# A change to a kernel

A Trainium2 kernel in Tile. Each change is traced through the code before it is run; then its result is given, and at the end why.

## The inputs

From the reference program:

~~~python
kernel_name = 'mk_seq_postln_d1_jaxref_r4_66ff6c'
~~~

The reference program's inputs, by name, type and shape:

~~~text
L0_attn_hidden_states: float32 [1, 2048, 512]
L0_attn_w_qa: float32 [384, 512]
L0_attn_q_a_ln_w: float32 [384]
L0_attn_w_qb: float32 [3072, 384]
L0_attn_w_kva: float32 [192, 512]
L0_attn_kv_a_ln_w: float32 [128]
L0_attn_w_kvb: float32 [4096, 128]
L0_attn_w_o: float32 [512, 2048]
L0_ffn_weight: float32 [512, 512]
L0_ffn_scale_weight: float32 [512]
L0_ffn_bias: float32 [512]
~~~

## The kernel

This version passes the check below.

~~~python
import math
from contextlib import ExitStack
import concourse.bass as bass
import concourse.tile as tile
from concourse import mybir
from concourse._compat import with_exitstack
from concourse.masks import make_identity
F16 = mybir.dt.float16
BF16 = mybir.dt.bfloat16
F32 = mybir.dt.float32
F32R = mybir.dt.float32r
AF = mybir.ActivationFunctionType
ALU = mybir.AluOpType
AX = mybir.AxisListType
PSUM = bass.MemoryType.PSUM
DRAM = bass.MemoryType.DRAM
P = 128
S = 2048
HID = 512
H = 16
LT = 3
KT = 4
NB = 4
QB = 512
NPAIR = H // 2
SM_SCALE = 192 ** -0.5
V_UP = 1024.0
P_UP = 16384.0
NEG = -1.0e30
def chunks(nk):
    if nk <= 512:
        return [[(0, max(nk, 256))]]
    if nk <= 1024:
        return [[(0, nk // 2), (nk // 2, nk // 2)]]
    if nk == 1152:
        return [[(0, 384), (384, 384)], [(768, 384)]]
    r = nk - 1024
    if r <= 512:
        return [[(0, 512), (512, 512)], [(1024, r)]]
    return [[(0, 512), (512, 512)], [(1024, r // 2), (1024 + r // 2, r // 2)]]
@with_exitstack
def mla_block(ctx: ExitStack, tc: tile.TileContext, a, out):
    nc = tc.nc
    dram = ctx.enter_context(tc.tile_pool(name="dram", bufs=1, space=DRAM))
    const = ctx.enter_context(tc.tile_pool(name="const", bufs=1))
    small = ctx.enter_context(tc.tile_pool(name="small", bufs=6))
    def move(queue, dst, src):
        queue.dma_start(dst.bitcast(F32), src.bitcast(F32))
    def split(ps, h, l, scale=None):
        if scale is None:
            nc.scalar.activation(h, ps, AF.Copy)
            nc.vector.tensor_tensor(l, ps, h.bitcast(F32), ALU.subtract)
        else:
            nc.scalar.activation(h, ps, AF.Copy, scale=scale)
            nc.vector.scalar_tensor_tensor(l, ps, scale, h.bitcast(F32), ALU.mult, ALU.subtract)
    cq_d = [dram.tile([P, 2, LT, QB], F32R, name=f"cq_d{b}") for b in range(NB)]
    wq_d = [dram.tile([P, 2, LT, 512], F32R, name=f"wq_d{g}") for g in range(4)]
    wpe_d = [dram.tile([P, 2, LT, 256], F32R, name=f"wpe_d{g}") for g in range(4)]
    wvo_d = [dram.tile([P, 2, 2, HID], F32R, name=f"wvo_d{p}") for p in range(NPAIR)]
    pe_d = [dram.tile([2, 2, P, QB], F32R, name=f"pe_d{g}") for g in range(2)]
    ot_d = [[dram.tile([P, 4, 256], F32, name=f"ot_d{b}_{p}") for p in range(NPAIR)] for b in range(NB)]
    ident = const.tile([P, P], F32, name="ident")
    make_identity(nc, ident)
    identb = const.tile([P, P], BF16, name="identb")
    nc.vector.tensor_copy(identb, ident)
    maskb = const.tile([P, P], BF16, name="maskb")
    nc.gpsimd.dma_start(maskb, a["mask"])
    ones = const.tile([P, 1], F32, name="ones")
    nhalf = const.tile([P, 4], F32, name="nhalf")
    nc.vector.memset(nhalf, -0.5)
    nc.scalar.activation(ones, nhalf[:, 0:1], AF.Copy, scale=-2.0)
    qln = const.tile([P, LT], F32, name="qln")
    nc.scalar.dma_start(qln, a["qln"])
    kvln = const.tile([P, 1], F32, name="kvln")
    nc.scalar.dma_start(kvln, a["kvln"])
    kvln_o = const.tile([P, 1], F32, name="kvln_o")
    nc.vector.tensor_scalar_mul(kvln_o, kvln, 1.0 / (V_UP * P_UP))
    rq = const.tile([P, S // P], F32, name="rq")
    ctx_kv = ctx.enter_context(ExitStack())
    kv = ctx_kv.enter_context(tc.tile_pool(name="kv", bufs=1))
    Kn = kv.tile([P, 2, S], F32R, name="Kn")
    Kp = kv.tile([P, 2, S], F32R, name="Kp")
    V = [kv.tile([P, 2, 4, P], F16, name=f"V{b}") for b in range(NB)]
    with tc.tile_pool(name="ps_w", bufs=1, space=PSUM) as ps_w:
        ramp = V[3][:, 0].rearrange("p t d -> p (t d)")
        nc.vector.memset(ramp, 0.0)
        idle = ps_w.tile([P, 512], F32, name="idle")
        for _ in range(10):
            nc.tensor.matmul(idle, ramp[:, :P], ramp, start=True, stop=True)
    blk = ctx.enter_context(tc.tile_pool(name="blk", bufs=2, side="right"))
    ctx_p = ctx.enter_context(ExitStack())
    prj = ctx_p.enter_context(tc.tile_pool(name="prj", bufs=1, side="right"))
    psum = {}
    ctx_a = ctx.enter_context(ExitStack())
    psum["m"] = ctx_a.enter_context(tc.tile_pool(name="ps_m0", bufs=4, space=PSUM, side="right"))
    psum["s"] = ctx_a.enter_context(tc.tile_pool(name="ps_s0", bufs=2, space=PSUM))
    blk0 = ctx_a.enter_context(tc.tile_pool(name="blk0", bufs=2))
    pa = ctx_a.enter_context(tc.tile_pool(name="pa", bufs=1))
    pa2 = ctx_a.enter_context(tc.tile_pool(name="pa2", bufs=2))
    def split_tile(raw, n, name, step):
        h = pa.tile([P, KT, n], F32R, name=f"{name}_h")
        l = pa.tile([P, KT, n], F32R, name=f"{name}_l")
        for i in range(0, KT, step):
            split(raw[:, i : i + step], h[:, i : i + step], l[:, i : i + step])
        return h, l
    def weights_q(g, direct=None):
        if direct is None:
            wk = pa.tile([P, 4, P], F32, tag="wk", name=f"wk{g}")
            nc.scalar.dma_start(wk, a["wk"][:, 4 * g : 4 * g + 4])
        else:
            wk = direct[2]
        for lt in range(LT):
            sc = qln[:, lt : lt + 1]
            if direct is None:
                raw = pa2.tile([P, 256], F32, tag="wraw", name=f"rpe{g}_{lt}", bufs=4)
                nc.scalar.dma_start(raw, a["wpe"][:, lt, g])
            else:
                raw = direct[4][:, lt]
            if direct is None:
                to = pa2.tile([P, 2, 256], F32R, tag="st", name=f"wpst{g}_{lt}")
            else:
                to = direct[1][:, :, lt]
            split(raw, to[:, 0], to[:, 1], sc)
            move(nc.sync, wpe_d[g][:, :, lt], to)
        for lt in range(LT):
            sc = qln[:, lt : lt + 1]
            if direct is None:
                raw = pa2.tile([P, 4, P], F32, tag="wraw", name=f"wqb{g}_{lt}", bufs=4)
                nc.scalar.dma_start(raw, a["wqb"][g, :, lt])
            else:
                raw = direct[3][:, lt]
            ps = psum["m"].tile([P, 512], F32, tag="m", name=f"ps_wq{g}_{lt}")
            for j in range(4):
                nc.tensor.matmul(ps[:, j * P : (j + 1) * P], raw[:, j, :], wk[:, j, :], start=True, stop=True)
            st = pa2.tile([P, 2, 512], F32R, tag="st", name=f"wst{g}_{lt}")
            if direct is None:
                split(ps, st[:, 0], st[:, 1], sc)
                move(nc.sync, wq_d[g][:, :, lt], st)
            else:
                to = direct[0][:, :, lt]
                split(ps[:, :256], to[:, 0], to[:, 1], sc)
                split(ps[:, 256:], st[:, 0, 256:], st[:, 1, 256:], sc)
                move(nc.sync, wq_d[g][:, :, lt, :256], to)
                move(nc.sync, wq_d[g][:, :, lt, 256:], st[:, :, 256:])
            yield
    def weights_o(pool):
        def load(h):
            wv = pool.tile([P, P], F32, tag="wv", name=f"wv{h}")
            state["queue"].dma_start(wv, a["wv"][:, h])
            wo = pool.tile([P, HID], F32, tag="wo", name=f"wo{h}")
            state["queue"].dma_start(wo, a["wo"][:, h])
            return wv, wo
        raw = load(0)
        for h in range(H):
            wv, wo = raw
            if h + 1 < H:
                raw = load(h + 1)
            ps = psum["m"].tile([P, 512], F32, tag="m", name=f"ps_wo{h}")
            nc.tensor.matmul(ps, wv, wo, start=True, stop=True)
            st = pool.tile([P, 2, HID], F32R, tag="st", name=f"wost{h}", bufs=1)
            split(ps, st[:, 0], st[:, 1], kvln_o)
            put_off(wvo_d[h // 2][:, :, h % 2].bitcast(F32), st.bitcast(F32))
            yield
    def rsqrt(dst, ms, n, eps):
        t = small.tile([P, 4], F32, tag="rs", name="rs_t")
        nc.gpsimd.tensor_scalar_add(t[:, :n], ms, eps)
        nc.gpsimd.tensor_tensor(dst, t[:, :n], nhalf[:, :n], ALU.pow)
    def project_x(hb, wkv, wqa, direct=None, raws=None):
        b, o = hb // 2, (hb % 2) * 256
        half = slice(o, o + 256)
        xh = pa2.tile([P, KT, 256], F32R, tag="xh", name=f"xh{hb}")
        xl = pa2.tile([P, KT, 256], F32R, tag="xl", name=f"xl{hb}")
        for kt in range(0, KT, 2):
            if raws is None:
                xr = pa2.tile([P, 2, 256], F32, tag="wraw", name=f"xr{hb}_{kt}", bufs=4)
                nc.scalar.dma_start(xr, a["xT"][hb, :, kt : kt + 2])
            else:
                xr = raws[:, kt : kt + 2]
            split(xr, xh[:, kt : kt + 2], xl[:, kt : kt + 2])
        csk = pa.tile([P, 2, 2, 64], F32, tag="csk", name=f"csk{hb}")
        nc.scalar.dma_start(csk, a["csk"][hb])
        yield
        flip = []
        for i in range(2):
            ps = psum["m"].tile([P, 512], F32, tag="m", name=f"ps_kv{hb}_{i}")
            cols = slice(i * P, (i + 1) * P)
            n = 0
            for kt in range(KT):
                for x_, w_ in ((xh, wkv[0]), (xh, wkv[1]), (xl, wkv[0])):
                    nc.tensor.matmul(ps[:, :256], x_[:, kt, cols], w_[:, kt, :], start=n == 0, stop=n == 11)
                    n += 1
            junk = pa2.tile([P, P], F32, tag="junk", name="junk")
            ms = small.tile([P, 1], F32, tag="ms", name="ms")
            nc.scalar.activation(junk, ps[:, :P], AF.Square, scale=P ** -0.5, accum_out=ms)
            rot = pa2.tile([P, 2, 64], F32, tag="rot", name="rot")
            nc.vector.tensor_tensor(
                rot, ps[:, P:256].rearrange("p (a d) -> p a d", a=2), csk[:, i], ALU.mult
            )
            rk = small.tile([P, 2], F32, tag="rk", name="rk")
            rsqrt(rk[:, 0:1], ms, 1, 1e-6)
            nk = pa2.tile([P, P], F32, tag="nk", name="nk")
            nc.vector.tensor_scalar(nk, ps[:, :P], rk[:, 0:1], None, ALU.mult)
            kp = pa2.tile([P, 2, 64], F32, tag="kp", name="kp")
            for d in range(2):
                nc.gpsimd.tensor_tensor(kp[:, d, :], rot[:, 0, :], rot[:, 1, :], ALU.add)
            t = 2 * (hb % 2) + i
            vh, vl = V[b][:, 0, t, :], V[b][:, 1, t, :]
            nc.scalar.activation(vh, nk, AF.Copy, scale=V_UP)
            nc.vector.scalar_tensor_tensor(vl, nk, V_UP, vh, ALU.mult, ALU.subtract)
            flip.append((nk, kp))
            if i:
                query_norms()
            yield
        acc = pa2.tile([P, 256], F32, tag="acc", name=f"acc{hb}")
        for lt in range(LT):
            ps = psum["m"].tile([P, 512], F32, tag="m", name=f"ps_cq{hb}_{lt}")
            n = 0
            for kt in range(KT):
                for w_, x_ in ((wqa[0], xh), (wqa[0], xl), (wqa[1], xh)):
                    nc.tensor.matmul(
                        ps[:, :256], w_[:, kt, lt * P : (lt + 1) * P], x_[:, kt, :], start=n == 0, stop=n == 11
                    )
                    n += 1
            if direct is None:
                st = pa2.tile([P, 2, 256], F32R, tag="st", name=f"cqst{hb}_{lt}")
                split(ps[:, :256], st[:, 0], st[:, 1])
                move(nc.sync, cq_d[b][:, :, lt, half], st)
            else:
                split(ps[:, :256], direct[:, 0, lt, half], direct[:, 1, lt, half])
            sq = pa2.tile([P, 256], F32, tag="sq", bufs=1, name=f"sq{hb}_{lt}") if lt else acc
            nc.scalar.activation(sq, ps[:, :256], AF.Square, scale=(LT * P) ** -0.5)
            if lt:
                nc.vector.tensor_tensor(acc, acc, sq, ALU.add)
            if lt == 1:
                pt = psum["m"].tile([P, 2, 2, P], F32, tag="m", name=f"ps_kt{hb}")
                for i, (nk, kp) in enumerate(flip):
                    nc.tensor.transpose(pt[:, 0, i, :], nk, ident)
                    nc.tensor.transpose(pt[:, 1, i, :], kp.rearrange("p a d -> p (a d)"), ident)
                cols = slice(hb * 256, (hb + 1) * 256)
                for k_, K in ((0, Kn), (1, Kp)):
                    split(pt[:, k_].rearrange("p a c -> p (a c)"), K[:, 0, cols], K[:, 1, cols])
            yield
        norms.append((hb, acc))
    norms = []
    def query_norms():
        while norms:
            hb, acc = norms.pop()
            ps = psum["m"].tile([P, 512], F32, tag="m", name=f"ps_rq{hb}")
            for t in range(2):
                nc.tensor.matmul(ps[:, t : t + 1], acc[:, t * P : (t + 1) * P], ones, start=True, stop=True)
            msq = small.tile([P, 2], F32, tag="msq", name="msq")
            nc.vector.tensor_copy(msq, ps[:, :2])
            rc = rq[:, 2 * hb : 2 * hb + 2]
            rsqrt(rc, msq, 2, 1e-6)
            nc.gpsimd.tensor_scalar_mul(rc, rc, SM_SCALE)
    state = {"queue": nc.gpsimd}
    later = []
    def put_off(dst, src, n=0):
        if state["queue"] is nc.gpsimd:
            nc.gpsimd.dma_start(dst, src)
        else:
            later.append([n, dst, src])
    def put_in(all=False):
        kept = []
        for n, dst, src in later:
            if n == 0 or all:
                nc.sync.dma_start(dst, src)
            else:
                kept.append([n - 1, dst, src])
        later[:] = kept
    def load_block(b):
        if b == NB:
            return
        cq = prj.tile([P, 2, LT, QB], F32R, tag="cq", name=f"cq{b}")
        if b:
            move(state["queue"], cq, cq_d[b])
        cs = prj.tile([P, 2, QB], F32, tag="cs", name=f"cs{b}")
        (state["queue"] if b else nc.sync).dma_start(cs, a["csq"][b])
        state["cq"], state["cs"] = cq, cs
    def load_wq(b, p):
        if b == NB:
            return
        w = state["wq", b, p] = prj.tile([P, 2, LT, 256], F32R, tag="wq", name=f"wq{b}_{p}")
        c0 = (p % 2) * 256
        move(state["queue"], w, wq_d[p // 2][:, :, :, c0 : c0 + 256])
    def load_wpe(b, g):
        if b == NB:
            return
        w = state["wpe", b, g] = prj.tile([P, 2, LT, 256], F32R, tag="wpe", name=f"wpe{b}_{g}")
        move(state["queue"], w, wpe_d[g])
    def project_pe(b, g, direct=None):
        if direct is None and ("wpe", b, g) not in state:
            load_wpe(b, g)
        w = state.pop(("wpe", b, g)) if direct is None else direct
        cq, cs = state["cq"], state["cs"]
        prod = prj.tile([P, 2, 2, QB], F32, tag="prod", name=f"prod{b}_{g}")
        for x in range(2):
            ps = psum["m"].tile([P, QB], F32, tag="m", name=f"ps_pe{b}_{g}_{x}")
            n = 0
            for lt in range(LT):
                for i, k in ((0, 0), (0, 1), (1, 0)):
                    nc.tensor.matmul(
                        ps, w[:, i, lt, x * P : (x + 1) * P], cq[:, k, lt, :], start=n == 0, stop=n == 8
                    )
                    n += 1
            for k in range(2):
                nc.vector.tensor_tensor(prod[:, k, x, :], ps, cs[:, k ^ x, :], ALU.mult)
            if x:
                if b or g == 3:
                    load_wpe(*((b, g + 1) if g < 3 else (b + 1, 0)))
            yield
        rp, tp = prod[:, 0], prod[:, 1]
        eng = nc.vector if (b, g) == (0, 0) else nc.gpsimd
        eng.tensor_tensor(rp[:, 0, :], rp[:, 0, :], rp[:, 1, :], ALU.subtract)
        eng.tensor_tensor(rp[:, 1, :], tp[:, 0, :], tp[:, 1, :], ALU.add)
        ph = prj.tile([P, 2, QB], F32R, tag="ph", name=f"ph{b}_{g}")
        pl = tp.bitcast(F32R)
        nc.scalar.activation(ph, rp, AF.Copy)
        if b:
            nc.vector.tensor_tensor(pl, rp, ph.bitcast(F32), ALU.subtract)
        pe = blk.tile([P, 4, QB], F32R, tag="pe", name=f"pe{b}_{g}")
        if b == 0 or (b, g) == (1, 0):
            for j in range(4):
                q = slice(32 * j, 32 * j + 32)
                for x in range(2):
                    nc.scalar.activation(pe[32 * x : 32 * x + 32, j, :], rp[q, x, :], AF.Copy)
                    (nc.gpsimd if (b, g) == (0, 0) and j % 2 else nc.vector).tensor_tensor(
                        pe[64 + 32 * x : 96 + 32 * x, j, :], rp[q, x, :], ph[q, x, :].bitcast(F32), ALU.subtract
                    )
        else:
            for i, src in enumerate((ph, pl)):
                put_off(pe_d[g % 2][i].rearrange("x p n -> p x n").bitcast(F32), src.bitcast(F32))
            for i in range(2):
                for x in range(2):
                    r0 = 64 * i + 32 * x
                    put_off(
                        pe[r0 : r0 + 32].bitcast(F32),
                        pe_d[g % 2][i, x].rearrange("(j r) n -> r j n", j=4).bitcast(F32),
                        1,
                    )
        state["pe", b, g] = pe
    def project_nope(b, p, direct=None):
        if direct is None and ("wq", b, p) not in state:
            load_wq(b, p)
        w = state.pop(("wq", b, p)) if direct is None else direct
        cq = state["cq"]
        qn = blk.tile([P, 2, 2, QB], F32R, tag="qn", name=f"qn{b}_{p}")
        for j in range(2):
            ps = psum["m"].tile([P, QB], F32, tag="m", name=f"ps_qn{b}_{p}_{j}")
            n = 0
            for lt in range(LT):
                for i, k in ((0, 0), (0, 1), (1, 0)):
                    nc.tensor.matmul(
                        ps, w[:, i, lt, j * P : (j + 1) * P], cq[:, k, lt, :], start=n == 0, stop=n == 8
                    )
                    n += 1
            split(ps, qn[:, 0, j, :], qn[:, 1, j, :], kvln)
            if j == 1:
                state["qn", b, p] = qn
                if b or p == NPAIR - 1:
                    load_wq(*((b, p + 1) if p + 1 < NPAIR else (b + 1, 0)))
                if p == NPAIR - 1:
                    load_block(b + 1)
            yield
    def project(b, p):
        if p % 2 == 0:
            yield from project_pe(b, p // 2)
        yield from project_nope(b, p)
    def score(ps, c0, w, b, p, j, qt, masked):
        qs = slice(qt * P, (qt + 1) * P)
        qn = state["qn", b, p]
        pe = state["pe", b, p // 2]
        qh, ql = qn[:, 0, j, qs], qn[:, 1, j, qs]
        qp = pe[:, 2 * (p % 2) + j, qs]
        by_product = b == 0 or b == 3 and j == 0
        ops = [(qh, Kn, 0), (qh, Kn, 1), (ql, Kn, 0), (qp, Kp, 0), (qp, Kp, 1)]
        n = 0
        for lhs, K, i in ops:
            nc.tensor.matmul(ps[:, :w], lhs, K[:, i, c0 : c0 + w], start=n == 0, stop=n == 4)
            if n == 1 and masked is not None and by_product:
                nc.tensor.matmul(ps[:, masked : masked + P], identb, maskb, start=False, stop=False)
            n += 1
        if masked is not None and not by_product:
            dg = ps[:, masked : masked + P]
            nc.vector.tensor_tensor(dg, dg, maskb, ALU.add)
    def head_scores(pool, b, p, j, qt, nk, prev):
        t = 4 * b + qt
        r = rq[:, t : t + 1]
        cks = chunks(nk)
        nt = len(cks)
        neg = small.tile([P, 2], F32, tag="neg", name="neg")
        tiles = []
        for ti, ck in enumerate(cks):
            if b == 2 and ti == 1:
                ps = psum["t"].tile([P, 1, 512], F32, tag="t", name=f"s{b}_{p}_{qt}_{j}_{ti}", bufs=2)
            else:
                ps = psum["s"].tile(
                    [P, 2, 512], F32, tag="s", name=f"s{b}_{p}_{qt}_{j}_{ti}", bufs=2 if b == 2 else 3
                )
            w = ck[0][1]
            for ci, (c0, w) in enumerate(ck):
                d = nk - P - c0
                score(ps[:, ci, :], c0, w, b, p, j, qt, d if 0 <= d < w else None)
            v = ps[:, : len(ck), :w]
            if ti == nt - 1 == 0:
                next(prev, None)
            nc.vector.tensor_reduce(neg[:, ti : ti + 1], v, axis=AX.XY, op=ALU.max, negate=True)
            tiles.append((v, ck[0][0], len(ck), w))
            if ti < nt - 1:
                next(prev, None)
                next(prev, None)
        bias = small.tile([P, 1], F32, tag="bias", name="bias")
        if nt == 1:
            nc.vector.tensor_scalar(bias, neg[:, 0:1], r, None, ALU.mult)
        else:
            nc.vector.tensor_scalar(bias, neg[:, 0:1], neg[:, 1:2], r, ALU.min, ALU.mult)
        for _ in prev:
            pass
        pr = pool.tile([P, nk], F32, tag="pr", name=f"pr{b}_{p}_{qt}_{j}")
        sums = small.tile([P, 2], F32, tag="sums", name="sums")
        for ti, (v, c0, n, w) in enumerate(tiles):
            nc.scalar.activation(
                pr[:, c0 : c0 + n * w].rearrange("p (a c) -> p a c", a=n),
                v,
                AF.Exp,
                bias=bias,
                scale=r,
                accum_out=sums[:, ti : ti + 1],
            )
        inv = small.tile([P, 1], F32, tag="inv", name="inv")
        if nt == 1:
            nc.vector.tensor_scalar(inv, sums[:, 0:1], 1.0 / P_UP, None, ALU.mult)
        else:
            nc.vector.tensor_scalar(inv, sums[:, 0:1], sums[:, 1:2], 1.0 / P_UP, ALU.add, ALU.mult)
        nc.vector.reciprocal(inv, inv)
        return pr, inv
    def head_probs(pool, b, p, j, qt, nk, PT, pr, inv):
        hl = pool.tile([P, 2, nk], F16, tag="hl", name=f"hl{b}_{p}_{qt}_{j}")
        step = nk if nk <= 1024 else nk // 2
        cuts = [slice(c, c + step) for c in range(0, nk, step)]
        for c in cuts:
            nc.scalar.activation(hl[:, 0, c], pr[:, c], AF.Copy, scale=inv)
        yield
        for c in cuts:
            nc.vector.scalar_tensor_tensor(hl[:, 1, c], pr[:, c], inv, hl[:, 0, c], ALU.mult, ALU.subtract)
            if c != cuts[-1]:
                yield
        n2 = 2 * nk
        nc.sync.dma_start_transpose(
            PT[:, j * n2 : (j + 1) * n2].rearrange("p (k q) -> p k q", q=P), hl.rearrange("p a c -> p (a c)")
        )
        put_in()
    def pair_scores(pool, b, p, qt, nk):
        t = 4 * b + qt
        r = rq[:, t : t + 1]
        w = max(nk, 256)
        ps = psum["s"].tile([P, 2, 512], F32, tag="s", name=f"s{b}_{p}_{qt}")
        for j in range(2):
            score(ps[:, j, :], 0, w, b, p, j, qt, nk - P)
        neg = small.tile([P, 2], F32, tag="neg", name="neg")
        nc.vector.tensor_reduce(neg, ps[:, :, :nk], axis=AX.X, op=ALU.max, negate=True)
        bias = small.tile([P, 2], F32, tag="bias", name="bias")
        nc.vector.tensor_scalar(bias, neg, r, None, ALU.mult)
        pr = pool.tile([P, 2, nk], F32, tag="pr", name=f"pr{b}_{p}_{qt}")
        sums = small.tile([P, 2], F32, tag="sums", name="sums")
        for j in range(2):
            nc.scalar.activation(
                pr[:, j, :], ps[:, j, :nk], AF.Exp, bias=bias[:, j : j + 1], scale=r, accum_out=sums[:, j : j + 1]
            )
        inv = small.tile([P, 2], F32, tag="inv", name="inv")
        nc.vector.tensor_scalar(inv, sums, 1.0 / P_UP, None, ALU.mult)
        nc.vector.reciprocal(inv, inv)
        return pr, inv
    def pair_probs(pool, b, p, qt, nk, PT, pr, inv):
        hl = pool.tile([P, 2, 2, nk], F16, tag="hl", name=f"hl{b}_{p}_{qt}")
        for j in range(2):
            iv = inv[:, j : j + 1]
            nc.scalar.activation(hl[:, j, 0, :], pr[:, j, :], AF.Copy, scale=iv)
            nc.vector.scalar_tensor_tensor(hl[:, j, 1, :], pr[:, j, :], iv, hl[:, j, 0, :], ALU.mult, ALU.subtract)
        nc.sync.dma_start_transpose(
            PT[:, : 4 * nk].rearrange("p (k q) -> p k q", q=P), hl.rearrange("p j a c -> p (j a c)")
        )
        yield
    def values(b, p, qt, nk, PT):
        kts = nk // P
        v = PT[:, : 4 * nk].rearrange("p (j a k q) -> p j a k q", j=2, a=2, k=kts)
        ps = psum["m"].tile([P, 512], F32, tag="m", name=f"o{b}_{p}_{qt}")
        n = 0
        for k in range(kts):
            if k == kts // 2:
                yield
            vt = V[k // 4]
            for i, l in ((0, 0), (0, 1), (1, 0)):
                nc.tensor.matmul(
                    ps[:, :256], vt[:, i, k % 4, :], v[:, :, l, k, :], start=n == 0, stop=n == 3 * kts - 1
                )
                n += 1
        ot = blk.tile([P, 256], F32, tag="ot", name=f"ot{b}_{p}_{qt}")
        nc.scalar.activation(ot, ps[:, :256], AF.Copy)
        put_off(ot_d[b][p][:, qt, :], ot)
        yield
    fillers = []
    def fill(n=1):
        while n > 0 and fillers:
            try:
                next(fillers[0])
                n -= 1
            except StopIteration:
                fillers.pop(0)
    def drain():
        while fillers:
            fill()
    wkv_r = blk.tile([P, KT, 256], F32, tag="pe", name="wkv_r")
    wqa_r = blk.tile([P, KT, LT * P], F32, tag="pe", name="wqa_r")
    x_r = [blk.tile([P, KT, 256], F32, tag="qn", name=f"x_r{hb}") for hb in range(2)]
    wqb_r = prj.tile([P, LT, 4, P], F32, tag="prod", name="wqb_r")
    wpe_r = prj.tile([P, LT, 256], F32, tag="ph", name="wpe_r")
    wk0 = pa.tile([P, 4, P], F32, tag="wk", name="wk0")
    for kt in range(0, KT, 2):
        nc.sync.dma_start(x_r[0][:, kt : kt + 2], a["xT"][0, :, kt : kt + 2])
        nc.sync.dma_start(wkv_r[:, kt : kt + 2], a["wkv"][:, kt : kt + 2])
    for kt in range(0, KT, 2):
        nc.sync.dma_start(wqa_r[:, kt : kt + 2], a["wqa"][:, kt : kt + 2])
    nc.sync.dma_start(x_r[1], a["xT"][1])
    nc.sync.dma_start(wk0, a["wk"][:, 0:4])
    nc.sync.dma_start(wqb_r, a["wqb"][0])
    nc.sync.dma_start(wpe_r, a["wpe"][:, :, 0])
    load_block(0)
    wpe0 = prj.tile([P, 2, LT, 256], F32R, tag="wpe", name="wpe0_0")
    wq0 = prj.tile([P, 2, LT, 256], F32R, tag="wq", name="wq0_0")
    wkv = split_tile(wkv_r, 256, "wkv", 2)
    wqa = split_tile(wqa_r, LT * P, "wqa", 1)
    for hb in range(2):
        for _ in project_x(hb, wkv, wqa, state["cq"], x_r[hb]):
            pass
    for _ in weights_q(0, (wq0, wpe0, wk0, wqb_r, wpe_r)):
        pass
    query_norms()
    for _ in project_nope(0, 0, wq0):
        pass
    for _ in project_pe(0, 0, wpe0):
        pass
    for _ in weights_q(1):
        pass
    def rest_of_x():
        for i in range(2, 8):
            yield from project_x(i, wkv, wqa)
        query_norms()
    def rest_of_w():
        for g in range(2, 4):
            yield from weights_q(g)
    side = [rest_of_x(), rest_of_w()]
    probs, vals = [], []
    def flush():
        while probs:
            for _ in probs.pop():
                pass
    def units(pool, ring, b):
        lag = min(ring.shape[1] // (2048 * (b + 1)) - 1, 3)
        for p in range(NPAIR):
            put_in(True)
            if p + 1 < NPAIR:
                fillers.append(project(b, p + 1))
            elif b + 1 < NB:
                fillers.append(project(b + 1, 0))
            if b == NB - 1 and p == NPAIR - 1:
                ctx_p.close()
                state["pcr"] = ctx.enter_context(tc.tile_pool(name="pcr", bufs=2, side="right", reuse_waits="tile"))
            for qt in range(4):
                nk = (4 * b + qt + 1) * P
                if (b, p, qt) == (0, NPAIR - 1, 3):
                    s0, PT = -4 * nk, prj.tile([P, 4 * nk], F16, tag="prod", name="carry")
                else:
                    s0 = room(2048 * (b + 1), ring.shape[1])
                    PT = ring[:, s0 : s0 + 4 * nk]
                vg = values(b, p, qt, nk, PT)
                if nk <= 512:
                    pi = pair_scores(pool, b, p, qt, nk)
                    flush()
                    probs.append(pair_probs(pool, b, p, qt, nk, PT, *pi))
                    fill()
                    next(side[0], None)
                    if p and qt % 2:
                        next(side[1], None)
                    if qt % 2:
                        next(side[0], None)
                    run_values(lag)
                    run_values(lag)
                else:
                    for j in range(2):
                        prev = probs.pop() if probs else iter(())
                        pi = head_scores(pool, b, p, j, qt, nk, prev)
                        probs.append(head_probs(pool, b, p, j, qt, nk, PT, *pi))
                        if b == 2 and j == 0 and qt % 2:
                            next(side[0])
                        early = b == 1 and p + 1 < NPAIR
                        if j != early or qt == 0 and (early or b == 2 and p > 0):
                            fill()
                        run_values(lag)
                vals.append([vg, 0, s0, s0 + 4 * nk])
            drain()
    def half_values():
        next(vals[0][0])
        vals[0][1] += 1
        if vals[0][1] == 2:
            vals.pop(0)
    def run_values(depth):
        for _ in range(1 + len(vals) - depth):
            half_values()
    def room(n, size):
        while True:
            for c in range(0, size - n + 1, n):
                if all(c + n <= v[2] or c >= v[3] for v in vals):
                    return c
            if len(vals) == 1:
                flush()
            half_values()
    def finish():
        flush()
        while vals:
            half_values()
    ring0 = pa.tile([P, 3 * 2048], F16, name="ring0")
    units(blk0, ring0, 0)
    for g in side:
        for _ in g:
            pass
    flush()
    while len(vals) > 1:
        half_values()
    ctx_a.close()
    ctx_m = ctx.enter_context(ExitStack())
    psum["m"] = ctx_m.enter_context(tc.tile_pool(name="ps_m", bufs=2, space=PSUM, side="right", reuse_waits="tile"))
    blk13 = ctx_m.enter_context(tc.tile_pool(name="blk13", bufs=2, reuse_waits="tile"))
    ring = blk13.tile([P, 12 * 2048], F16, name="ring", bufs=1)
    side[:] = [weights_o(blk13)]
    state["queue"] = nc.sync
    with tc.manual_schedule(engines={mybir.EngineType.PE, mybir.EngineType.SP}):
        for b in range(1, NB):
            with ExitStack() as ctx_s:
                for k in ("t", "s") if b == 2 else "s":
                    psum[k] = ctx_s.enter_context(
                        tc.tile_pool(name=f"ps_{k}{b}", bufs=1, space=PSUM, reuse_waits="tile")
                    )
                units(blk13, ring, b)
        put_in(True)
    state["queue"] = nc.gpsimd
    pcr = state["pcr"]
    wvo = [pcr.tile([P, 2, 2, HID], F32R, name=f"wvo{p}", bufs=1) for p in range(2)]
    for p in range(2):
        move(nc.gpsimd, wvo[p], wvo_d[p])
    ps_a = ctx.enter_context(tc.tile_pool(name="ps_a", bufs=4, space=PSUM, reuse_waits="tile"))
    finish()
    ctx_m.close()
    ctx_kv.close()
    ps_f = ctx.enter_context(tc.tile_pool(name="ps_f", bufs=2, space=PSUM, reuse_waits="tile"))
    pc = ctx.enter_context(tc.tile_pool(name="pc", bufs=1, reuse_waits="tile"))
    wvo += [pc.tile([P, 2, 2, HID], F32R, name=f"wvo{p}") for p in range(2, 6)]
    for p in range(2, 6):
        move(nc.gpsimd, wvo[p], wvo_d[p])
    fsc = pc.tile([P, HID], F32, name="fsc")
    nc.gpsimd.dma_start(fsc, a["fsc"].partition_broadcast(P))
    fb = pc.tile([P, HID], F32, name="fb")
    nc.gpsimd.dma_start(fb, a["fb"].partition_broadcast(P))
    fw = pc.tile([P, 2, KT, HID], F32R, name="fw")
    ohl = [[pc.tile([P, 4, 256], F32R, name=f"ohl{p}_{i}") for i in range(2)] for p in range(4)]
    wvo += [pc.tile([P, 2, 2, HID], F32R, name=f"wvo{p}") for p in range(6, NPAIR)]
    for p in range(6, NPAIR):
        move(nc.gpsimd, wvo[p], wvo_d[p])
    def load_fw(kt):
        raw = pc.tile([P, HID], F32, tag="xb", name=f"fraw{kt}", bufs=2)
        nc.scalar.dma_start(raw, a["fw"][:, kt])
        nc.vector.tensor_tensor(raw, raw, fsc, ALU.mult)
        split(raw, fw[:, 0, kt, :], fw[:, 1, kt, :])
    def layer_norm(dst, src):
        st = small.tile([P, 6], F32, tag="bn", name="bn")
        nc.vector.bn_stats(st, src)
        mv = small.tile([P, 2], F32, tag="mv", name="mv")
        nc.vector.bn_aggr(mv, st)
        r = small.tile([P, 1], F32, tag="lnr", name="lnr")
        rsqrt(r, mv[:, 1:2], 1, 1e-5)
        nc.vector.tensor_scalar(dst, src, mv[:, 0:1], r, ALU.subtract, ALU.mult)
    def latent(b, p, last):
        o = pcr.tile([P, 4, 256], F32, tag="o", name=f"o{b}_{p}")
        nc.sync.dma_start(o, ot_d[b][p])
        if last and p >= 4:
            oh, ol = ohl[p - 4]
        else:
            oh = pcr.tile([P, 4, 256], F32R, tag="oh", name=f"oh{b}_{p}")
            ol = pcr.tile([P, 4, 256], F32R, tag="ol", name=f"ol{b}_{p}")
        split(o, oh, ol)
        return oh, ol
    def accumulate(acc, p, t, oh, ol):
        for j in range(2):
            c = slice(j * P, (j + 1) * P)
            for n, (l, i) in enumerate(((oh, 0), (oh, 1), (ol, 0))):
                nc.tensor.matmul(
                    acc,
                    l[:, t, c],
                    wvo[p][:, i, j, :],
                    start=p == 0 and j == 0 and n == 0,
                    stop=p == NPAIR - 1 and j == 1 and n == 2,
                )
    def residual(b, t, acc):
        x = pc.tile([P, HID], F32, tag="x", name=f"x{b}_{t}", bufs=4)
        nc.sync.dma_start(x, a["x"][4 * b + t])
        nc.vector.tensor_tensor(x, acc, x, ALU.add)
        return x
    def first_norm(b, t, x):
        x1 = pc.tile([P, HID], F32, tag="x1", name=f"x1_{b}_{t}", bufs=4)
        layer_norm(x1, x)
        return x1
    def ffn(t, x1):
        pt = ps_f.tile([P, KT, P], F32, tag="tp", name=f"tp{t}")
        for kt in range(KT):
            nc.tensor.transpose(pt[:, kt, :], x1[:, kt * P : (kt + 1) * P], ident)
        xt = pc.tile([P, 2, KT, P], F32R, tag="xt", name=f"xt{t}", bufs=2)
        split(pt, xt[:, 0], xt[:, 1])
        xb = pc.tile([P, HID], F32, tag="xb", name=f"xb{t}", bufs=2)
        nc.gpsimd.tensor_tensor(xb, x1, fb, ALU.add)
        yield 1
        ps = ps_f.tile([P, HID], F32, tag="ff", name=f"ff{t}")
        n = 0
        for kt in range(KT):
            for l, i in ((0, 0), (0, 1), (1, 0)):
                nc.tensor.matmul(ps, xt[:, l, kt, :], fw[:, i, kt, :], start=n == 0, stop=n == 11)
                n += 1
        nc.vector.tensor_tensor(xb, ps, xb, ALU.add)
        layer_norm(xb, xb)
        nc.sync.dma_start(out[0, t * P : (t + 1) * P, :], xb)
    late = []
    def advance(n=1):
        for _ in range(n):
            if late and next(late[0], None) is None:
                late.pop(0)
    ET = mybir.EngineType
    CUT = 2
    with tc.manual_schedule(engines={ET.PE}):
        order = [(b, p) for b in range(NB) for p in range(NPAIR)]
        cuts = {order[0]: latent(0, 0, False)}
        for b in range(NB):
            last = b == NB - 1
            accs = [ps_a.tile([P, HID], F32, tag="acc", name=f"acc{b}_{t}") for t in range(4)]
            for p in range(CUT if last else NPAIR):
                nxt = order[NPAIR * b + p + 1]
                cuts[nxt] = latent(*nxt, nxt[0] == NB - 1)
                for t in range(4):
                    accumulate(accs[t], p, t, *cuts[b, p])
                    if (p, t) in ((1, 2), (2, 0), (2, 2), (3, 0), (3, 2), (4, 0), (4, 2), (5, 0)):
                        advance()
                if b == 0 and p >= 4:
                    load_fw(p - 4)
            if last:
                for p in range(CUT + 1, NPAIR):
                    cuts[b, p] = latent(b, p, True)
            if not last:
                xs = [residual(b, t, accs[t]) for t in range(4)]
                late += [ffn(4 * b + t, first_norm(b, t, xs[t])) for t in range(4)]
                continue
            for t in range(4):
                for i, p in enumerate(range(CUT, NPAIR)):
                    accumulate(accs[t], p, t, *cuts[b, p])
                    advance(((2, 0, 0, 1, 1, 0), (1, 1, 0, 1, 1, 0), (1, 0, 1, 0, 1, 0), (0, 0, 0, 0, 1, 0))[t][i])
                late.append(ffn(4 * b + t, first_norm(b, t, residual(b, t, accs[t]))))
        while late:
            advance()
def _layout(i):
    import numpy as np
    x = np.asarray(i["L0_attn_hidden_states"])[0]
    wqa = np.asarray(i["L0_attn_w_qa"])
    wqb = np.asarray(i["L0_attn_w_qb"]).reshape(H, 192, LT * P)
    wkva = np.asarray(i["L0_attn_w_kva"])
    wkvb = np.asarray(i["L0_attn_w_kvb"]).reshape(H, 256, P)
    wo = np.asarray(i["L0_attn_w_o"])
    d = {}
    d["x"] = x.reshape(S // P, P, HID)
    d["xT"] = x.T.reshape(KT, P, 2 * NB, 256).transpose(2, 1, 0, 3)
    pe = wkva[P:]
    w = np.concatenate([wkva[:P], pe, pe[32:], pe[:32]], 0)
    d["wkv"] = w.T.reshape(KT, P, 256).transpose(1, 0, 2)
    d["wqa"] = wqa.T.reshape(KT, P, LT * P).transpose(1, 0, 2)
    d["qln"] = np.asarray(i["L0_attn_q_a_ln_w"]).reshape(LT, P).T
    d["kvln"] = np.asarray(i["L0_attn_kv_a_ln_w"]).reshape(P, 1)
    d["wqb"] = wqb[:, :P].reshape(4, 4, P, LT, P).transpose(0, 2, 3, 1, 4)
    wpe = wqb[:, P:].reshape(4, 4, 2, 32, LT, P)
    d["wpe"] = wpe.transpose(5, 4, 0, 2, 1, 3).reshape(P, LT, 4, 256)
    d["wk"] = wkvb[:, :P].transpose(1, 0, 2)
    d["wv"] = wkvb[:, P:].transpose(1, 0, 2)
    d["wo"] = wo.T.reshape(H, P, HID).transpose(1, 0, 2)
    d["fw"] = np.asarray(i["L0_ffn_weight"]).T.reshape(KT, P, HID).transpose(1, 0, 2)
    d["fsc"] = np.asarray(i["L0_ffn_scale_weight"])
    d["fb"] = np.asarray(i["L0_ffn_bias"])
    f32 = np.float32
    power = (10000.0 ** (np.arange(0, 64, 2) / 64)).astype(f32)
    freqs = np.outer(np.arange(S, dtype=f32), f32(1) / power).astype(f32)
    cos = np.cos(freqs.astype(np.float64)).astype(f32)
    sin = np.sin(freqs.astype(np.float64)).astype(f32)
    csq = np.stack([np.tile(cos.T, (4, 1)), np.tile(sin.T, (4, 1))], 1)
    d["csq"] = csq.reshape(P, 2, NB, QB).transpose(2, 0, 1, 3)
    csk = np.stack([np.concatenate([cos, cos], 1), np.concatenate([-sin, sin], 1)], 1)
    d["csk"] = csk.reshape(2 * NB, 2, P, 2, 64).transpose(0, 2, 1, 3, 4)
    d["mask"] = np.triu(np.full((P, P), NEG, f32), 1)
    return {k: np.ascontiguousarray(v) for k, v in d.items()}
def kernel(**inputs):
    import concourse.bacc as bacc
    from concourse.bass_utils import run_bass_kernel_spmd
    arrays = _layout(inputs)
    nc = bacc.Bacc("TRN2", target_bir_lowering=False, num_devices=1)
    args = {
        k: nc.dram_tensor(f"in_{k}_dram", v.shape, mybir.dt.from_np(v.dtype), kind="ExternalInput").ap()
        for k, v in arrays.items()
    }
    out = nc.dram_tensor("out_0_dram", (1, S, HID), F32, kind="ExternalOutput").ap()
    with tile.TileContext(nc, schedule_with_timeline_sim=True) as tc:
        mla_block(tc, args, out)
    r = run_bass_kernel_spmd(nc, [{f"in_{k}_dram": v for k, v in arrays.items()}], core_ids=[0])
    return r.results[0]["out_0_dram"]
~~~

## The check

Each version is built for the chip and then run in the instruction-level simulator with its race detector on. The run must end, and the outputs must be finite and agree with the reference within bounds. A version can fail by a data race, a semaphore race, a deadlock, NaN or inf, wrong values, a read of memory that it has not written, or a refusal by the build. The simulator fills memory that was never written with NaN and refuses most reads of bytes that still belong to an earlier tile. Tile gives a tile its slot at its first write; tiles of one tag take their slots in the order in which the code first writes them, while other ready work may be reordered; a deadlock over slots is found when the kernel is built.

## Change 1, to the kernel above

~~~diff
--- before.py
+++ after.py
@@ -56,8 +56,6 @@
     cq_d = [dram.tile([P, 2, LT, QB], F32R, name=f"cq_d{b}") for b in range(NB)]
     wq_d = [dram.tile([P, 2, LT, 512], F32R, name=f"wq_d{g}") for g in range(4)]
     wpe_d = [dram.tile([P, 2, LT, 256], F32R, name=f"wpe_d{g}") for g in range(4)]
-    wvo_d = [dram.tile([P, 2, 2, HID], F32R, name=f"wvo_d{p}") for p in range(NPAIR)]
-    pe_d = [dram.tile([2, 2, P, QB], F32R, name=f"pe_d{g}") for g in range(2)]
     ot_d = [[dram.tile([P, 4, 256], F32, name=f"ot_d{b}_{p}") for p in range(NPAIR)] for b in range(NB)]
     ident = const.tile([P, P], F32, name="ident")
     make_identity(nc, ident)
@@ -143,23 +141,11 @@
                 move(nc.sync, wq_d[g][:, :, lt, :256], to)
                 move(nc.sync, wq_d[g][:, :, lt, 256:], st[:, :, 256:])
             yield
-    def weights_o(pool):
-        def load(h):
-            wv = pool.tile([P, P], F32, tag="wv", name=f"wv{h}")
-            state["queue"].dma_start(wv, a["wv"][:, h])
-            wo = pool.tile([P, HID], F32, tag="wo", name=f"wo{h}")
-            state["queue"].dma_start(wo, a["wo"][:, h])
-            return wv, wo
-        raw = load(0)
-        for h in range(H):
-            wv, wo = raw
-            if h + 1 < H:
-                raw = load(h + 1)
-            ps = psum["m"].tile([P, 512], F32, tag="m", name=f"ps_wo{h}")
-            nc.tensor.matmul(ps, wv, wo, start=True, stop=True)
-            st = pool.tile([P, 2, HID], F32R, tag="st", name=f"wost{h}", bufs=1)
-            split(ps, st[:, 0], st[:, 1], kvln_o)
-            put_off(wvo_d[h // 2][:, :, h % 2].bitcast(F32), st.bitcast(F32))
+    def value_output(p, wvo, wv, wo, pool, tag):
+        for j in range(2):
+            ps = pool.tile([P, HID], F32, tag=tag, name=f"ps_wo{2 * p + j}")
+            nc.tensor.matmul(ps, wv[j], wo[j], start=True, stop=True)
+            split(ps, wvo[:, 0, j, :], wvo[:, 1, j, :], kvln_o)
             yield
     def rsqrt(dst, ms, n, eps):
         t = small.tile([P, 4], F32, tag="rs", name="rs_t")
@@ -314,30 +300,20 @@
         eng.tensor_tensor(rp[:, 0, :], rp[:, 0, :], rp[:, 1, :], ALU.subtract)
         eng.tensor_tensor(rp[:, 1, :], tp[:, 0, :], tp[:, 1, :], ALU.add)
         ph = prj.tile([P, 2, QB], F32R, tag="ph", name=f"ph{b}_{g}")
-        pl = tp.bitcast(F32R)
         nc.scalar.activation(ph, rp, AF.Copy)
-        if b:
-            nc.vector.tensor_tensor(pl, rp, ph.bitcast(F32), ALU.subtract)
         pe = blk.tile([P, 4, QB], F32R, tag="pe", name=f"pe{b}_{g}")
-        if b == 0 or (b, g) == (1, 0):
-            for j in range(4):
-                q = slice(32 * j, 32 * j + 32)
-                for x in range(2):
-                    nc.scalar.activation(pe[32 * x : 32 * x + 32, j, :], rp[q, x, :], AF.Copy)
-                    (nc.gpsimd if (b, g) == (0, 0) and j % 2 else nc.vector).tensor_tensor(
-                        pe[64 + 32 * x : 96 + 32 * x, j, :], rp[q, x, :], ph[q, x, :].bitcast(F32), ALU.subtract
-                    )
-        else:
-            for i, src in enumerate((ph, pl)):
-                put_off(pe_d[g % 2][i].rearrange("x p n -> p x n").bitcast(F32), src.bitcast(F32))
-            for i in range(2):
-                for x in range(2):
-                    r0 = 64 * i + 32 * x
-                    put_off(
-                        pe[r0 : r0 + 32].bitcast(F32),
-                        pe_d[g % 2][i, x].rearrange("(j r) n -> r j n", j=4).bitcast(F32),
-                        1,
-                    )
+        quick = b == 0 or g == 0
+        for j in range(4):
+            q = slice(32 * j, 32 * j + 32)
+            for x in range(2):
+                to = pe[32 * x : 32 * x + 32, j, :]
+                if quick:
+                    nc.scalar.activation(to, rp[q, x, :], AF.Copy)
+                else:
+                    nc.gpsimd.tensor_copy(to, rp[q, x, :])
+                (nc.gpsimd if not quick or (b, g) == (0, 0) and j % 2 else nc.vector).tensor_tensor(
+                    pe[64 + 32 * x : 96 + 32 * x, j, :], rp[q, x, :], ph[q, x, :].bitcast(F32), ALU.subtract
+                )
         state["pe", b, g] = pe
     def project_nope(b, p, direct=None):
         if direct is None and ("wq", b, p) not in state:
@@ -559,13 +535,33 @@
         lag = min(ring.shape[1] // (2048 * (b + 1)) - 1, 3)
         for p in range(NPAIR):
             put_in(True)
+            if b and p % 2 == 0 and p + 2 < NPAIR:
+                fillers.append(project_pe(b, p // 2 + 1))
             if p + 1 < NPAIR:
-                fillers.append(project(b, p + 1))
+                fillers.append(project(b, p + 1) if b == 0 else project_nope(b, p + 1))
             elif b + 1 < NB:
                 fillers.append(project(b + 1, 0))
+            if b == NB - 1 and p == NPAIR - 2:
+                wv = state["wv"] = blk.tile([P, H, P], F32, tag="pe", name="wv")
+                nc.sync.dma_start(wv, a["wv"])
+                wo = state["wo"] = [pool.tile([P, 4, HID], F32, tag="wo", name="wo0", bufs=1)]
+                nc.sync.dma_start(wo[0], a["wo"][:, 0:4])
             if b == NB - 1 and p == NPAIR - 1:
                 ctx_p.close()
-                state["pcr"] = ctx.enter_context(tc.tile_pool(name="pcr", bufs=2, side="right", reuse_waits="tile"))
+                pcr = state["pcr"] = ctx.enter_context(
+                    tc.tile_pool(name="pcr", bufs=2, side="right", reuse_waits="tile")
+                )
+                wvo = state["wvo"] = [pcr.tile([P, 2, 2, HID], F32R, name=f"wvo{p}", bufs=1) for p in range(2)]
+                wv, wo = state["wv"], state["wo"]
+                for i in range(2):
+                    fillers.append(
+                        value_output(
+                            i, wvo[i], [wv[:, 2 * i + j] for j in range(2)], [wo[0][:, 2 * i + j] for j in range(2)],
+                            psum["m"], "m",
+                        )
+                    )
+                wo.append(blk.tile([P, 4, HID], F32, tag="qn", name="wo1"))
+                nc.sync.dma_start(wo[1], a["wo"][:, 4:8])
             for qt in range(4):
                 nk = (4 * b + qt + 1) * P
                 if (b, p, qt) == (0, NPAIR - 1, 3):
@@ -591,8 +587,9 @@
                         prev = probs.pop() if probs else iter(())
                         pi = head_scores(pool, b, p, j, qt, nk, prev)
                         probs.append(head_probs(pool, b, p, j, qt, nk, PT, *pi))
-                        if b == 2 and j == 0 and qt % 2:
-                            next(side[0])
+                        if (b, p, qt, j) == (1, 0, 0, 0):
+                            half_values()
+                            half_values()
                         early = b == 1 and p + 1 < NPAIR
                         if j != early or qt == 0 and (early or b == 2 and p > 0):
                             fill()
@@ -632,7 +629,7 @@
     psum["m"] = ctx_m.enter_context(tc.tile_pool(name="ps_m", bufs=2, space=PSUM, side="right", reuse_waits="tile"))
     blk13 = ctx_m.enter_context(tc.tile_pool(name="blk13", bufs=2, reuse_waits="tile"))
     ring = blk13.tile([P, 12 * 2048], F16, name="ring", bufs=1)
-    side[:] = [weights_o(blk13)]
+    side[:] = []
     state["queue"] = nc.sync
     with tc.manual_schedule(engines={mybir.EngineType.PE, mybir.EngineType.SP}):
         for b in range(1, NB):
@@ -644,28 +641,23 @@
                 units(blk13, ring, b)
         put_in(True)
     state["queue"] = nc.gpsimd
-    pcr = state["pcr"]
-    wvo = [pcr.tile([P, 2, 2, HID], F32R, name=f"wvo{p}", bufs=1) for p in range(2)]
-    for p in range(2):
-        move(nc.gpsimd, wvo[p], wvo_d[p])
+    pcr, wvo, wv, wo = (state[k] for k in ("pcr", "wvo", "wv", "wo"))
+    for i, tag in ((2, "pe"), (3, "qn")):
+        wo.append(blk.tile([P, 4, HID], F32, tag=tag, name=f"wo{i}"))
+        nc.sync.dma_start(wo[i], a["wo"][:, 4 * i : 4 * i + 4])
     ps_a = ctx.enter_context(tc.tile_pool(name="ps_a", bufs=4, space=PSUM, reuse_waits="tile"))
     finish()
     ctx_m.close()
     ctx_kv.close()
     ps_f = ctx.enter_context(tc.tile_pool(name="ps_f", bufs=2, space=PSUM, reuse_waits="tile"))
     pc = ctx.enter_context(tc.tile_pool(name="pc", bufs=1, reuse_waits="tile"))
-    wvo += [pc.tile([P, 2, 2, HID], F32R, name=f"wvo{p}") for p in range(2, 6)]
-    for p in range(2, 6):
-        move(nc.gpsimd, wvo[p], wvo_d[p])
+    wvo += [pc.tile([P, 2, 2, HID], F32R, name=f"wvo{p}") for p in range(2, NPAIR)]
     fsc = pc.tile([P, HID], F32, name="fsc")
     nc.gpsimd.dma_start(fsc, a["fsc"].partition_broadcast(P))
     fb = pc.tile([P, HID], F32, name="fb")
     nc.gpsimd.dma_start(fb, a["fb"].partition_broadcast(P))
     fw = pc.tile([P, 2, KT, HID], F32R, name="fw")
     ohl = [[pc.tile([P, 4, 256], F32R, name=f"ohl{p}_{i}") for i in range(2)] for p in range(4)]
-    wvo += [pc.tile([P, 2, 2, HID], F32R, name=f"wvo{p}") for p in range(6, NPAIR)]
-    for p in range(6, NPAIR):
-        move(nc.gpsimd, wvo[p], wvo_d[p])
     def load_fw(kt):
         raw = pc.tile([P, HID], F32, tag="xb", name=f"fraw{kt}", bufs=2)
         nc.scalar.dma_start(raw, a["fw"][:, kt])
@@ -745,6 +737,12 @@
                 cuts[nxt] = latent(*nxt, nxt[0] == NB - 1)
                 for t in range(4):
                     accumulate(accs[t], p, t, *cuts[b, p])
+                    if b == 0 and p + 2 < NPAIR and t == 1:
+                        heads = [2 * (p + 2) + j for j in range(2)]
+                        for _ in value_output(
+                            p + 2, wvo[p + 2], [wv[:, h] for h in heads], [wo[h // 4][:, h % 4] for h in heads], ps_f, "ff"
+                        ):
+                            pass
                     if (p, t) in ((1, 2), (2, 0), (2, 2), (3, 0), (3, 2), (4, 0), (4, 2), (5, 0)):
                         advance()
                 if b == 0 and p >= 4:
~~~

### Trace

**Step 1, the diff by hunk.**
- DRAM: `wvo_d` and `pe_d` are removed.
- `weights_o` becomes `value_output`: one PSUM tile per head, split straight into SBUF `wvo`.
- `project_pe`: `pl` and the DRAM bounce go. Every `pe` is built by 32-partition copies and subtracts, on GpSimd when `not quick`.
- `units`: for b>=1, `project_pe(b, p//2+1)` is queued two pairs early. `wv` takes tag "pe", `wo0` a new blk13 tag, `wo1` tag "qn"; `wvo0/1` are written inside the loop.
- `half_values()` twice at (1,0,0,0), and `next(side[0])` is removed.
- `side[:] = []`. After the loop `wo2` takes "pe" and `wo3` takes "qn".
- `wvo[2..7]` are computed in the final phase through `ps_f` tag "ff".

**Step 2, names removed.** Is a deleted tensor still read? Every `wvo_d` move is deleted, and both `pe_d` uses are deleted. `pl` has no reader left. `side[0]` is indexed only in the `nk <= 512` branch, which runs for b=0 (nk 128..512), while `side` still holds two generators. For b=1 the first nk is 640.

**Step 3, the contents of `pe`.** Rows 0..63 come from `pe[32*x : 32*x+32, j]`, rows 64..127 from `pe[64+32*x : 96+32*x, j]`, with j=0..3 and x=0,1. All 128 rows × 4 × 512 are written. The old DMA put row `64*i+32*x+r` from `pe_d[i, x]` at row 32j+r, the same mapping. The old `pl` was `rp - ph`, the same value as now.

**Step 4, operands of the new GpSimd work.** `nc.gpsimd.tensor_copy(to, rp[q, x, :])` reads SBUF at partition 32j and writes SBUF at 32x, one input, no PSUM. The subtract has both inputs at partition 32j and its output at 64+32x, the form already issued on GpSimd for (0,0) with odd j. Could the high part differ from `ph`? Both round fp32 `rp` to an F32R output; the Trainium skill does not say whether the two engines round identically. A last-bit difference would be a small error in a split product. The copy after the GpSimd `tensor_tensor` on `rp` can cross Q7 cores at the write to `pe`, but it reads the same partitions as the prior write, and the data tile dependency is visible to Tile.

**Step 5, the schedule of `project_pe`.** b=1: p=0 queues g=1, p=2 g=2, p=4 g=3; p=6 fails `p + 2 < NPAIR`. At p=7, `project(b+1, 0)` makes g=0. `drain()` ends each pair, so pair 2 finds `state["pe",1,1]`. Pair 1 uses g=0.
- Slots of tag "pe" (2): pe1_0 replaces pe0_2 (pairs 4,5) during pair 7. pe1_1 replaces pe0_3, whose scores ended with b=0. pe1_2, written at p=2, replaces pe1_0, whose last reader was pair 1. pe1_3, at p=4, replaces pe1_1 (pairs 2,3). Every reader precedes the new writer.
- Is `state["cq"]` still block b's? `load_block(b+1)` runs in `project_nope(b, 7)` at p=6; g=3 ran at p=4. Yes.
- `load_wpe` for g+1 is emitted after the x=1 matmuls of g, and wpe has one slot. At g=3 it loads (b+1,0); b+1==NB returns.

**Step 6, the carry tile.** `carry` sits in tag "prod", one slot, still unread when block 1 begins (`while len(vals) > 1`). `prod1_1` is now wanted in pair 0. Can its write wait on a value matmul placed later on PE? At (1,0,0,0) the two `half_values()` run before `fill()`. `early` is True, so `0 != True` makes `fill()` follow them. With kts=4, `values` yields at k=2 and at the end, so two halves finish and pop it. The fillers do not advance inside `head_scores` (only `prev` does, and `probs` was flushed). `room` saw [-2048, 0) and returned 0. The carry's matmuls therefore stand ahead of project_pe's in the manual PE order. Its `put_off` waits in `later` until a `put_in`; one `ot` of two is held.

**Step 7, `wv` and `wo` in slots.** `wv` is 16·128·4 = 8192 bytes, as `pe` is (4·512·4). `wo` quarters are 4·512·4 = 8192, as `qn` is (2·2·512·4).
- (3,6): `wv` is the next "pe" after pe3_3 and takes pe3_2's slot, last read by pair 5, whose scores are all emitted. The SP DMA waits on earlier PE work. Those scores need PSUM slots freed by Exps whose hl tiles depend on transposes already earlier on SP. No cycle forms.
- (3,7): `wo1` takes qn3_6's slot; qn3_7 was written during pair 6.
- After the loop, `wo2` replaces pe3_3 and `wo3` replaces qn3_7, both finished with pair 7.
- Nothing later asks for tag "pe" or "qn", so `wv` and `wo1..3` survive in `blk`, which stays open.
- `wo0` in blk13: 8 KiB against the former 2·0.5+2·2+4 = 9 KiB, so space shrinks. Heads 0..3 are consumed by pair 7's `drain()`, before `ctx_m.close()`.

**Step 8, indices.** `a["wv"]` is (128,16,128) and `a["wo"]` is (128,16,512). Fillers i=0,1 use heads 0..3 of wo[0]. In the last phase p=0 uses heads 4,5 → wo[1], p=2 heads 8,9 → wo[2], p=5 heads 14,15 → wo[3][:, 2..3]. wo has four entries.

**Step 9, `wvo` before use.** wvo0/1 come from pair 7. For b=0, `value_output(p+2)` runs at t==1, so wvo[2] is made at p=0 and wvo[7] at p=5; `accumulate` reads wvo[p] first at p. Both j halves and both parts are written. `wvo` sits in pcr over closed prj: 16+24 = 40 KiB against prj's 12+4+6+6+8+4 = 40 KiB, unchanged. All prj work ended with pair 6's drain.

**Step 10, PSUM.** "ff" has two one-bank slots; tp 2 + ff 2 + acc 4 = 8 banks. `start=True` clears only the ff tile's bank, so the open `acc` groups in other banks keep their bits, as the Trainium skill's PSUM page describes for `first_mm`. In pair 7, "m" (2 slots) may have one held by a half-done `values`; each `value_output` tile is freed by its own split, so the other cycles. `late` is empty in b=0, so ffn does not compete.

**Step 11, weighing.** The riskiest new access is prod1_1 over `carry`; the `(b, p, qt, j) == (1, 0, 0, 0)` block closes it. Second is `wv` over pe3_2, closed by pe3_3 being made at p=4. What remains is the GpSimd copy's rounding and legality, with no line against it. The forecast is that the version passes.

Verdict before the run: it passes the check (chance of passing: 85 in 100).

### Result

The version passed the check. It also gave the right result on a Trainium2 chip.

## Why change 1 passed

A near version deadlocked:

~~~text
DeadlockException: Deadlock detected!
Tile prod1_1_3411 (needed by I-3422, InstTensorTensor from kernel.py::293) is waiting for a slot of tag 'prod' of pool 'prj' (bufs=1); all of that tag's slots are held by carry_3298.
Tile ps_qn1_1_0_3512 (needed by I-3513, InstMatmult from kernel.py::329) is waiting for a slot of tag 'm' of pool 'ps_m' (bufs=2); all of that tag's slots are held by ps_pe1_1_0_3412, ps_pe1_1_1_3450.
If the tiles on a line above must be live at the same time, raise bufs= for their tag or give some of them another tag.
  line 808, in kernel: with tile.TileContext(nc, schedule_with_timeline_sim=True) as tc:
~~~

From that version to this one:

~~~diff
--- before.py
+++ after.py
@@ -588,4 +588,7 @@
                         pi = head_scores(pool, b, p, j, qt, nk, prev)
                         probs.append(head_probs(pool, b, p, j, qt, nk, PT, *pi))
+                        if (b, p, qt, j) == (1, 0, 0, 0):
+                            half_values()
+                            half_values()
                         early = b == 1 and p + 1 < NPAIR
                         if j != early or qt == 0 and (early or b == 2 and p > 0):
~~~

The weak place is `prod`, a one-slot tag of `prj`. `carry` holds it when block 1 begins, because `while len(vals) > 1` leaves its value generator pending. The change queues `project_pe(b, p // 2 + 1)` at p=0, so `prod1_1` is wanted within pair 0. The earlier kernel queued only `project(1, 1)` there, which is nope work; its `project_pe(1, 1)` came a pair later.

Two `half_values()` at `(1, 0, 0, 0)` put all of carry's matmuls ahead of the first `fill()`. PE is under `manual_schedule`, so that order holds.

Without them `lag` is 3 (24576 // 4096 − 1 = 5, capped), and `run_values` makes its first half only at qt=2. The fills at qt=0 issue `ps_pe1_1_0` and `ps_pe1_1_1`, whose products wait for `prod1_1`. The fill at qt=1 issues `ps_qn1_1_0`, which finds both `m` slots held. PE stops there, before the matmuls that would free `carry`. The message names exactly these tiles. The rule, from the code and the message: on an in-order engine, the reader that frees a slot must precede work that needs the slot.

The trace in hindsight. Step 6 decided it and named the protecting block; its counts recompute (two yields at kts=4, interval [-2048, 0)).

Step 4 is false where it sees the crossing only "at the write to `pe`". GpSimd cores are counted from the operand's start partition: `rp` is written from partition 0, but `rp[q, x, :]` starts at 32j, so for j=1 to 3 another core reads the bytes. The skill requires a semaphore wait there; the reliance on a dependency Tile sees is what remains.

Step 1 is wrong, harmlessly, to call the tag of `wo0` new: `weights_o(blk13)` already used tag "wo" in that pool, as step 7's 9 KiB count includes.

Step 4's rounding doubt is settled only to the check's tolerance, by both simulator and chip. The chip's right result also supports the GpSimd copy's legality.

To carry over. When work that takes a one-slot tag is queued earlier on a manually ordered engine, check that the last readers of the tile still holding that slot are issued first, and count the PSUM slots the waiting work holds.
